# A change to a kernel

A Trainium2 kernel in raw Bass. Each change is traced through the code before it is run; then its result is given, and at the end why.

## The inputs

The reference program's inputs, by name, type and shape:

~~~text
x: float32 [4, 512, 256]
ctx_1024: float32 [4, 512, 256]
mask_SxS2_bk1: bool [512, 512]
L0_xattn_Wq: float32 [256, 256]
L0_xattn_bq: float32 [256]
L0_xattn_Wk: float32 [256, 256]
L0_xattn_bk: float32 [256]
L0_xattn_Wv: float32 [256, 256]
L0_xattn_bv: float32 [256]
L0_xattn_Wo: float32 [256, 256]
L0_xattn_bo: float32 [256]
L0_ffn_W1: float32 [8, 256, 1024]
L0_ffn_b1: float32 [8, 1024]
L0_ffn_W2: float32 [8, 1024, 256]
L0_ffn_b2: float32 [8, 256]
L0_ffn_Wr: float32 [256, 8]
L0_ffn_br: float32 [8]
L1_xattn_wq_w: float32 [256, 1024]
L1_xattn_wq_b: float32 [1024]
L1_xattn_wk_w: float32 [256, 1024]
L1_xattn_wk_b: float32 [1024]
L1_xattn_wv_w: float32 [256, 1024]
L1_xattn_wv_b: float32 [1024]
L1_xattn_mk: float32 [1, 128, 1024]
L1_xattn_mv: float32 [1, 128, 1024]
L1_xattn_wo_w: float32 [1024, 256]
L1_xattn_wo_b: float32 [256]
L1_ffn_qweights: int32 [6, 256, 256]
L1_ffn_scales: float32 [6, 256, 16]
L1_ffn_biases: float32 [6, 256]
L1_ffn_lora_a: float32 [6, 32, 256]
L1_ffn_lora_b: float32 [6, 256, 32]
L1_ffn_ln_gamma: float32 [3, 256]
L1_ffn_ln_beta: float32 [3, 256]
~~~

## The kernel

This version passes the check below. Parts that the changes do not touch are left out, as marked.

~~~python
from contextlib import ExitStack
import concourse.bass as bass
from concourse import mybir
F32 = mybir.dt.float32
F32R = mybir.dt.float32r
BF16 = mybir.dt.bfloat16
I32 = mybir.dt.int32
U32 = mybir.dt.uint32
U8 = mybir.dt.uint8
ALU = mybir.AluOpType
ACT = mybir.ActivationFunctionType
AX = mybir.AxisListType.X
P = 128
B, S, D = 4, 512, 256
# ... lines 15 to 27 left out
PAIRS = H1 // 2
KT1 = NT + 1
NLIN, LR, GROUP = 6, 32, 16
# ... lines 31 to 37 left out
class Count:
    def __init__(self, sem, per, before=0, first=0):
        self.sem, self.per, self.before, self.first = sem, per, before, first
# ... lines 41 to 47 left out
    def wait_apart(self, eng, b, n, met, at):
        value = self.at(b, n)
        if not isinstance(value, int):
            value = eng.to_reg(value)
        eng.wait_ge(met, at)
        eng.wait_ge(self.sem, value)
def attention0(nc, x_all, A, held):
    with ExitStack() as ctx:
# ... lines 56 to 99 left out
        STEPS = (("query", "score", "score", "times_v", "maximum"),
                 ("key", "maximum", "score", "maximum", "score", "maximum"),
                 ("maximum", "score", "maximum", "score", "times_v", "maximum"),
                 ("maximum", "score", "maximum", "score", "maximum"),
                 ("maximum", "score", "maximum", "score", "times_v", "maximum"),
                 ("maximum", "score", "maximum", "score", "maximum"),
                 ("score", "score", "turn", "times_v"),
                 ("sums", "score", "score", "rows"))
        PARTS = len(STEPS)
        N_MAX = G0 * NT
        def steps(g, j, ahead):
            for what in STEPS[j]:
                if what in ("query", "key") and (g % 2 or g and not ahead):
                    continue
                if what == "rows" and (g != 1 or not ahead):
# ... lines 115 to 117 left out
                if what in ("maximum", "turn") and g + 1 >= NG0 and not ahead:
                    continue
                yield what
        FILLS = {"query": 1, "key": 1, "maximum": 1, "turn": 1, "rows": NT, "sums": 1}
        DVE_FILLS = {"maximum": 1, "rows": NT, "sums": 1}
# ... lines 123 to 233 left out
        def _(act):
# ... lines 235 to 256 left out
            def turn(b, ahead):
                fill = Fill()
                for g in range(NG0):
                    for j in range(PARTS):
                        heads = 0
                        for what in steps(g, j, ahead):
# ... lines 263 to 269 left out
                            elif what == "score":
# ... lines 271 to 273 left out
                            elif what == "times_v" and j == 0 and g:
# ... lines 275 to 286 left out
        def _(dve):
# ... lines 288 to 325 left out
            def maximum(b, fill, i):
# ... lines 327 to 335 left out
            def normalize(b, fill, freed, g):
# ... lines 337 to 343 left out
            def turn(b, ahead):
                fill = Fill()
                freed = 0
                for g in range(NG0):
                    i = 0
                    for j in range(PARTS):
                        for what in steps(g, j, ahead):
                            freed += DVE_FILLS.get(what, 0)
                            if what == "maximum":
                                maximum(b, fill, i)
# ... lines 354 to 356 left out
                            elif what == "rows":
                                turned_rows(b, fill)
                            elif what == "sums":
                                normalize(b, fill, freed, g - 1)
# ... lines 361 to 368 left out
                normalize(b, fill, freed + 1, NG0 - 1)
# ... lines 370 to 407 left out
            for i in range(N_MAX):
                maximum(-1, fill, i)
# ... lines 410 to 415 left out
        def _(pe):
# ... lines 417 to 459 left out
            def maximum(b, banks, g, i):
# ... lines 461 to 474 left out
            def score(b, g, j, i):
# ... lines 476 to 487 left out
            def times_v(b, g, kt):
                exp_done.wait(pe, b, PARTS * g + 2 * kt + 2)
                if kt == 0 and g:
                    o_read.wait(pe, b, g)
                for i in range(G0):
                    h = G0 * g + i
                    mm = pe.matmul(p_o[SLOT * i:SLOT * (i + 1), :], v[:, kt, h, :],
                                   probs[:, (2 * kt + i // 2) % 4, i % 2, :], start=(kt == 0), stop=(kt == NT - 1))
                mm.then_inc(pv_done.sem, 1)
            def turn(b, ahead):
# ... lines 498 to 500 left out
                for g in range(NG0):
                    i = 0
                    for j in range(PARTS):
                        head = 0
                        for what in steps(g, j, ahead):
                            if what in ("query", "key"):
                                project(b, banks, g // 2 + 1, ("query", "key").index(what))
                            elif what == "maximum":
                                maximum(b, banks, g + 1, i)
# ... lines 510 to 512 left out
                            elif what == "score":
                                score(b, g, j, head)
                                head += 1
                            elif what == "times_v" and j:
                                times_v(b, g, j // 2 - 1)
                            elif what == "times_v" and g:
                                times_v(b, g - 1, NT - 1)
                            elif what == "sums":
                                spread_sums(b, banks, g - 1)
                            elif what == "rows":
                                turn_rows(b, banks)
                times_v(b, NG0 - 1, NT - 1)
# ... lines 525 to 548 left out
            for i in range(N_MAX):
                maximum(-1, banks, NG0, i)
# ... lines 551 to 571 left out
def mixture_attention1(nc, x_all, A, held):
    with ExitStack() as ctx:
# ... lines 574 to 595 left out
        probs = sb("probs", [P, KT1, 2, S])
# ... lines 597 to 599 left out
        e_xn_t = o_norm[:, 0:4].rearrange("p (u c) n -> p u c n", u=2)
        zeros = o_norm[:, 4:7].rearrange("p a n -> p (a n)")
        xn = o_norm[:, PAIRS - 2:PAIRS, :].rearrange("p a (t d) -> p (a t) d", d=D)
        v = sb("v", [P, 2, NT, 2 * P])
        scrap = sb("o_raw", [P, 2, S])
        o_raw = scrap
        v_rows = v[:].rearrange("p g t d -> p (g t d)")
        e_rows = v_rows[:, 0:RING * TT * D].rearrange("p (r t d) -> p r t d", r=RING, t=TT)
        rows_t = o_raw[:].rearrange("p a (c n) -> p a c n", c=DC)
        small = o_raw[:].rearrange("p a n -> p (a n)")
        before = small[:, 0:P]
        expert_id, one_hot, logits, shifted, e_exps = (
            small[:, P * i:P * (i + 1)].rearrange("p (t e) -> p t e", e=E) for i in range(1, 6))
        tile_id, past = (small[:, P * i:P * i + TILES * E].rearrange("p (t e) -> p t e", e=E) for i in range(6, 8))
        hidden = probs[:, NT].rearrange("p i (c n) -> p (i c) n", n=CT)
        small_2 = probs[:, NT].rearrange("p i n -> p (i n)")
        upto = small_2[:, 0:4 * N_TILES * E].rearrange("p (k t e) -> p k t e", k=2, e=E)
        place = small_2[:, 4 * N_TILES * E:5 * N_TILES * E].rearrange("p (t e) -> p t e", e=E)
        over, steps_of = (small_2[:, at:at + E * STEPS_OF].rearrange("p (e k) -> p e k", e=E)
                          for at in (5 * N_TILES * E, 5 * N_TILES * E + E * STEPS_OF))
        yb = sb("yb", [P, RING * (TT + 1) * D])
        y = yb[:, 0:RING * TT * D].rearrange("p (r t d) -> p r t d", r=RING, t=TT)
        b2 = yb[:, RING * TT * D:RING * (TT + 1) * D].rearrange("p (r d) -> p r d", r=RING)
        wo = yb[:, 0:PAIRS * D].rearrange("p (a d) -> p a d", d=D)
        slot, gate, owner = sb("slot", [P, N_TILES], U32), sb("gate", [P, N_TILES]), sb("owner", [P, TILES], I32)
        wr = sb("wr", [P, DC, E])
        br = sb("br", [P, E])
        ident = sb("ident", [P, P])
        ones = sb("ones", [P, P])
        minus_half = sb("minus_half", [P, NT])
        e_stats = sb("e_stats", [P, N_TILES, 6])
        e_mean_var = sb("e_mean_var", [P, N_TILES, 2])
        e_rstd = sb("e_rstd", [P, N_TILES])
        top = sb("top", [P, N_TILES])
        e_total = sb("e_total", [P, N_TILES])
        chosen = sb("chosen", [P, N_TILES])
        ends = sb("ends", [P, 2, 2 * E])
        first = sb("first", [P, E])
        slot_f = sb("slot_f", [P, N_TILES])
        owner_f = sb("owner_f", [P, TILES])
        b1 = sb("b1", [P, RING, FC])
        ctx_t = sb("ctx_t", [P, DC, S])
        xn_t = sb("xn_t", [P, DC, S])
        stats = sb("stats", [P, NT, 6])
        mean_var = sb("mean_var", [P, NT, 2])
        rstd = sb("rstd", [P, NT])
        hi = sb("hi", [P, 2, S], F32R)
        lo = sb("lo", [P, 2, S], F32R)
        mem_hl = sb("mem_hl", [P, 2, PAIRS, MEM], F32R)
        mem_h1 = sb("mem_h1", [ROWS, 2, PAIRS, MEM], F32R)
        mem_v = sb("mem_v", [P, HD])
        max_ctx = sb("max_ctx", [P, 2 * NT])
        max_mem = sb("max_mem", [P, 2 * NT])
        mx = sb("mx", [P, 2 * NT])
        neg_max = sb("neg_max", [2 * NT, P], F32R)
        recip = sb("recip", [P, S])
        p_s = ps("p_s", [P, 2, 2, S])
        p_os = ps("p_os", [P, 2, S])
        p_m = ps("p_m", [P, 2, S])
        p_o, p_sum = p_os[:, 0, :], p_os[:, 1, :]
        p_h = p_s[:].rearrange("p a i n -> p (a i) n")
        p_y = p_os
        p_t = p_m[:, 0, :].rearrange("p (c n) -> p c n", c=DC)
        p_l = p_m[:, 1, 0:N_TILES * E].rearrange("p (t e) -> p t e", e=E)
        p_rank, p_rank_sum = p_y[:, 0, 0:N_TILES * E], p_y[:, 1, 0:N_TILES * E]
        cleared, e_filled, e_consts, e_loaded = sem("cleared"), sem("e_filled"), sem("e_consts"), sem("e_loaded")
        e_stats_done, e_rstd_ready, e_xn_ready = sem("e_stats_done"), sem("e_rstd_ready"), sem("e_xn_ready")
        e_turned_rows, copied, l_full = sem("e_turned_rows"), sem("copied"), sem("l_full")
        shifted_ready, exps_ready, hot_ready = sem("shifted_ready"), sem("exps_ready"), sem("hot_ready")
        ranked, step_done = sem("ranked"), sem("step_done")
        slots_ready, owner_ready, scattered = sem("slots_ready"), sem("owner_ready"), sem("scattered")
        rows_in = [Count(sem(f"rows_in{r}"), 16) for r in range(RING)]
        w_in = [Count(sem(f"w_in{r}"), 64) for r in range(RING)]
        turned = Count(sem("turned"), RING)
        rows_t_ready = Count(sem("rows_t_ready"), RING)
        h_full = Count(sem("h_full"), RING * FC)
        h_ready = Count(sem("h_ready"), RING * FC)
        h_used = Count(sem("h_used"), RING * FC)
        y_ready = Count(sem("y_ready"), RING)
        y_stored = Count(sem("y_stored"), 16 * RING)
# ... lines 680 to 689 stand in the diff
                if what == "value" and (p % 2 or p == PAIRS - 2 and not ahead):
                    continue
                if what == "rows" and (p != PAIRS - 4 or not ahead):
                    continue
                if what == "out" and (p != 1 or not behind):
                    continue
                if not ahead and (what in ("query", "key") and p + BRING >= PAIRS
                                  or what in ("maximum", "turn") and p + RANK >= PAIRS):
                    continue
                yield what
        FILLS = {"query": 1, "key": 1, "maximum": 1, "turn": 1, "value": 1, "rows": NT, "out": 1}
        DVE_FILLS = {"maximum": 1, "value": 1, "rows": NT, "out": 1}
        def fills(kinds, last_p=PAIRS - 1, last_kt=KT1 - 1):
            return sum(kinds.get(w, 0) for p in range(last_p + 1) for kt in range(KT1)
                       if p < last_p or kt <= last_kt for w in steps(p, kt, True, True))
        BEFORE = NT + 2 * BRING + 2 + RANK * (PER_MAX + 1)
        DVE_BEFORE = NT + 2 + RANK * PER_MAX
        PER = fills(FILLS)
        FIRST = NT
        BASE, DVE_BASE = BEFORE - FIRST, DVE_BEFORE - FIRST
        assert PER % 2 == 0
        loaded, filled_s, prep = sem("loaded"), sem("filled"), sem("prep")
        k_first, q_first = sem("k_first"), [sem(f"q_first{p}") for p in range(BRING)]
        mem_in = sem("mem_in")
        ctx_in = Count(sem("ctx_in"), 16, first=1)
        stats_done = Count(sem("stats_done"), 3, first=1)
        rstd_ready = Count(sem("rstd_ready"), 1, first=1)
        xn_ready = Count(sem("xn_ready"), 1, first=1)
        biased = Count(sem("biased"), 1, first=1)
        m_full = Count(sem("m_full"), PER, BASE, first=1)
        m_free = Count(sem("m_free"), fills(DVE_FILLS), DVE_BASE, first=1)
        scaled = sem("scaled")
        hi_ready = Count(sem("hi_ready"), 2 * PAIRS, first=1)
        split_ready = Count(sem("split_ready"), 2 * PAIRS, first=1)
        stacked = Count(sem("stacked"), 16 * 6 * PAIRS, -16 * 6 * BRING, first=1)
        mx_ready = Count(sem("mx_ready"), PAIRS, first=1)
        nm_ready = Count(sem("nm_ready"), PAIRS, first=1)
        nm_in = Count(sem("nm_in"), 16 * PAIRS, first=1)
        s_full = Count(sem("s_full"), KT1 * PAIRS, first=1)
        exp_done = Count(sem("exp_done"), KT1 * PAIRS, first=1)
        pv_done = Count(sem("pv_done"), KT1 * PAIRS, first=1)
        tile_added = Count(sem("tile_added"), NT * PAIRS, first=1)
        summed = Count(sem("summed"), PAIRS, first=1)
        o_read = Count(sem("o_read"), PAIRS, first=1)
        sum_read = Count(sem("sum_read"), PAIRS, first=1)
        norm_ready = Count(sem("norm_ready"), PAIRS, first=1)
        OPENING = (("key", 0), ("values", 0), ("key", 1), ("values", 1), ("key", 2), ("rows", 0), ("query", 0), ("query", 1),
                   ("maxima", 0), ("query", 2), ("maxima", 1))
        OPENING_FILLS = {"values": 1, "rows": NT, "maxima": PER_MAX + 1}
        bqk_ready, wo_in = sem("bqk_ready"), sem("wo_in")
        block = ctx.enter_context(nc.Block())
        class Fill:
            def __init__(self, start=0):
                self.n = start
            def bank(self):
                self.n += 1
                return p_m[:, (BASE + self.n - 1) % 2, :]
        @block.sync
        def _(sp):
            sp.dma_start(wr[:], A["L0_wr"]).then_inc(e_loaded, 16)
            sp.dma_start(br[:], A["L0_br"].partition_broadcast(P)).then_inc(e_loaded, 16)
            for dst, src in ((xn_t[:].rearrange("p c n -> p (c n)"), A["L1_mk"]), (mem_v[:], A["L1_mv"])):
                sp.dma_start(dst, src).then_inc(loaded, 16)
            sp.dma_start(ctx_t[:], A["ctx_t"][0]).then_inc(ctx_in.sem, 16)
            sp.wait_ge(e_filled, 1)
            part = TILES * CT // ZERO_PARTS
            for i in range(ZERO_PARTS):
                sp.dma_start(A["x_slots"][i * part:(i + 1) * part, :].rearrange("(p r) d -> p (r d)", p=P),
                             zeros[:]).then_inc(cleared, 16)
            def load_weights(i, r):
                e = sp.value_load(owner[0:1, bass.ds(i * RING + r, 1)], min_val=0, max_val=E - 1)
                sp.dma_start(w1[:, r, :, :], A["L0_w1"][bass.ds(e, 1)].rearrange("o p c f -> p (o c) f"))\
                  .then_inc(w_in[r].sem, 16)
                sp.dma_start(b1[:, r, :], A["L0_b1"][bass.ds(e, 1)].rearrange("o p c -> p (o c)"))\
                  .then_inc(w_in[r].sem, 16)
                sp.dma_start(b2[:, r, :], A["L0_b2"][bass.ds(e, 1)].rearrange("o p d -> p (o d)"))\
                  .then_inc(w_in[r].sem, 16)
                sp.dma_start(w2[:, r, :, :], A["L0_w2"][bass.ds(e, 1)].rearrange("o p c d -> p (o c) d"))\
                  .then_inc(w_in[r].sem, 16)
            def load_rows(i, r):
# ... lines 770 to 830 left out
        def _(pool):
# ... lines 832 to 876 left out
            def add_tile(b, p, kt):
                if kt > 1:
                    tile_added.wait(pool, b, NT * p + kt - 1)
                pv_done.wait(pool, b, KT1 * p + kt + 1)
                pool.tensor_tensor(probs[:, kt], probs[:, kt - 1], probs[:, kt], ALU.add)\
                    .then_inc(tile_added.sem, 1)
            def turn(b, ahead):
                for p in range(PAIRS):
                    if ahead and p == PAIRS - 5:
                        invert_deviation(b)
                    for kt in range(1, KT1):
# ... lines 888 to 904 left out
        def _(act):
# ... lines 906 to 935 left out
            def exps(b, p, kt):
                s_full.wait(act, b, KT1 * p + kt + 1)
# ... lines 938 to 941 left out
                act.activation(probs[:, kt, :, :], p_s[:, (KT1 * p + kt) % 2, :, :], ACT.Exp).then_inc(exp_done.sem, 1)
            def read_output(b, p):
                pv_done.wait(act, b, KT1 * (p + 1))
                norm_ready.wait(act, b, p - 1)
                act.activation(o_raw[:, p % 2, :], p_o[:], ACT.Copy).then_inc(o_read.sem, 1)
            def turn(b, ahead, behind):
                fill = Fill(0 if behind else FIRST)
                for p in range(PAIRS):
                    for kt in range(KT1):
                        heads = 0
                        for what in steps(p, kt, ahead, behind):
# ... lines 953 to 959 left out
                            elif what == "score":
# ... lines 961 to 963 left out
                            elif what == "times_v" and kt == 0 and (p or behind):
# ... lines 965 to 990 left out
        def _(dve):
# ... lines 992 to 1079 left out
            def begin_norm(b):
                xb = x_all[:, bass.ds((b + 1) * NT, NT), :]
                for t in range(NT):
                    last = dve.bn_stats(stats[:, t, :], xb[:, t, :])
                last.then_inc(stats_done.sem, 1)
                stats_done.wait_apart(dve, b, 3 + 1, prep, 3)
                for t in range(NT):
                    last = dve.bn_aggr(mean_var[:, t, :], stats[:, t, :])
                last.then_inc(stats_done.sem, 1)
                stats_done.wait(dve, b, 3 + 2)
                dve.tensor_scalar(rstd[:], mean_var[:, :, 1], EPS, None, ALU.add).then_inc(stats_done.sem, 1)
            def end_norm(b):
                xb = x_all[:, bass.ds((b + 1) * NT, NT), :]
                rstd_ready.wait(dve, b, 1 + 1)
                for t in range(NT):
                    last = dve.tensor_scalar(xn[:, t, :], xb[:, t, :], mean_var[:, t, 0:1], rstd[:, t:t + 1],
                                             ALU.subtract, ALU.mult)
                last.then_inc(xn_ready.sem, 1)
            def turned_rows(b, fill):
                for t in range(NT):
                    m = fill.bank()
                    m_full.wait(dve, b, fill.n)
                    dve.tensor_copy(xn_t[:, :, P * t:P * (t + 1)],
                                    m[:, 0:D].rearrange("p (c n) -> p c n", c=DC)).then_inc(m_free.sem, 1)
            def values(b, fill, group, half):
                m = fill.bank()
                m_full.wait(dve, b, fill.n)
                cols = bv[:, 2 * P * (group % 4):2 * P * (group % 4 + 1)]
                dve.tensor_tensor(v[:, group % 2, 2 * half:2 * half + 2, :], m.rearrange("p (t d) -> p t d", t=2),
                                  cols.unsqueeze(1).broadcast_to([P, 2, 2 * P]), ALU.add).then_inc(m_free.sem, 1)
            def split(b, p, n, m):
                hi_ready.wait(dve, b, 2 * p + n + 1)
                if n == 0:
                    stacked.wait(dve, b, 16 * 6 * p)
                if isinstance(b, int) and b == 0 and p == BRING:
                    for landed in q_first:
                        dve.wait_ge(landed, 16 * 3)
                    dve.wait_ge(k_first, 16 * 3 * BRING)
                dve.scalar_tensor_tensor(out=lo[:, n, :], in0=m, scalar=bqk[:, n, p % PAIRS:p % PAIRS + 1],
                                         in1=hi[:, n, :].bitcast(F32), op0=ALU.add, op1=ALU.subtract)\
                   .then_inc(split_ready.sem, 1)
            def maximum(b, fill, i):
                m = fill.bank()
                m_full.wait(dve, b, fill.n)
                head, t = i // (NT + 1), i % (NT + 1)
                if t < NT:
                    dve.tensor_reduce(max_ctx[:, NT * head + t:NT * head + t + 1], m, AX, ALU.max)\
                       .then_inc(m_free.sem, 1)
                else:
                    dve.tensor_reduce(max_mem[:, NT * head:NT * (head + 1)],
                                      m.rearrange("p (t n) -> p t n", n=MEM), AX, ALU.max)\
                       .then_inc(m_free.sem, 1)
            def join_maxima(b, done):
                m_free.wait(dve, b, done)
                dve.tensor_tensor(mx[:], max_ctx[:], max_mem[:], ALU.max).then_inc(mx_ready.sem, 1)
            def turn_maxima(b, fill, p):
                m = fill.bank()
                m_full.wait(dve, b, fill.n)
                nm_in.wait(dve, b, 16 * p)
                dve.tensor_scalar(neg_max[:], m[0:2 * NT, 0:P], -1.0, None, ALU.mult)\
                   .then_inc(nm_ready.sem, 1)
            def normalize(b, p):
                norm_ready.wait(dve, b, p)
                summed.wait(dve, b, p + 1)
                dve.reciprocal(recip[:], p_sum[:]).then_inc(sum_read.sem, 1)
                sum_read.wait(dve, b, p + 1)
                o_read.wait(dve, b, p + 1)
                dve.tensor_tensor(o_norm[:, p % PAIRS, :], o_raw[:, p % 2, :], recip[:], ALU.mult).then_inc(norm_ready.sem, 1)
            def add_output(b, fill, t, back):
                m = fill.bank()
                if t == 0:
                    biased.wait(dve, b, 1 - back)
                m_full.wait(dve, b, fill.n)
                xb = x_all[:, bass.ds((b - back) * NT, NT), :]
                dve.tensor_tensor(xb[:, t, :], xb[:, t, :], m[:, 0:D], ALU.add).then_inc(m_free.sem, 1)
            def turn(b, ahead, behind):
                fill = Fill(0 if behind else FIRST)
                freed = 0 if behind else FIRST
                for p in range(PAIRS):
                    i = half = 0
# ... lines 1160 to 1166 stand in the diff
                            elif what == "maximum":
                                maximum(b, fill, i)
                                i += 1
                                if i == PER_MAX:
                                    join_maxima(b, freed)
                            elif what == "turn":
                                turn_maxima(b, fill, p + RANK)
                            elif what == "value":
                                values(b, fill, p // 2 + 1, half)
                                half += 1
                            elif what == "rows":
                                turned_rows(b, fill)
                            elif what in ("query", "key"):
                                split(b, p + BRING, ("query", "key").index(what), fill.bank())
                    if ahead and p == PAIRS - 6:
                        begin_norm(b)
                    if ahead and p == PAIRS - 5:
                        end_norm(b)
                if not ahead:
                    normalize(b, PAIRS - 1)
                    for t in range(NT):
                        add_output(b, fill, t, 0)
            def open_split(n, p, at, order, freed):
                if freed:
                    dve.wait_ge(*freed)
                m = fill.bank()
                hi_ready.wait(dve, -1, 2 * PAIRS + order + 1)
                dve.scalar_tensor_tensor(out=lo[:, at, :], in0=m, scalar=bqk[:, n, p:p + 1],
                                         in1=hi[:, at, :].bitcast(F32), op0=ALU.add, op1=ALU.subtract)\
                   .then_inc(split_ready.sem, 1)
            dve.wait_ge(mem_in, 16 * 3)
            fill = Fill(PER - BASE)
            for what, p in OPENING:
                if what == "key":
                    open_split(1, p, 1, p, (k_first, 16 * 3 * p) if p else None)
                elif what == "values":
                    values(-1, fill, 4, p)
                elif what == "rows":
                    combine(0)
                    dve.wait_ge(combined, NT)
                    begin_norm(-1)
                    end_norm(-1)
                    turned_rows(-1, fill)
                elif what == "query":
                    open_split(0, p, p % 2, BRING + p,
                               ((k_first, 16 * 3 * BRING) if p == 1 else (q_first[p - 2], 16 * 3)) if p else None)
                    if p == 0:
                        combine(1)
                    elif p == 1:
                        combine(2)
                        combine(3)
                        dve.wait_ge(combined, N_TILES)
                else:
                    for i in range(PER_MAX):
                        maximum(-1, fill, i)
                    join_maxima(-1, m_free.per - DVE_BASE + DVE_BEFORE - (RANK - 1 - p) * PER_MAX)
                    turn_maxima(-1, fill, PAIRS + p)
            turn(0, True, False)
            with dve.Fori(1, B - 1) as b:
                turn(b, True, True)
            turn(B - 1, False, True)
        @block.tensor
        def _(pe):
            def turn_tokens(u):
                pe.wait_ge(e_xn_ready, u + 1)
                if u >= 2:
                    pe.wait_ge(copied, u - 1)
                for t in range(NT):
                    for c in range(DC):
                        mm = pe.transpose(p_h[:, 2 * (u % 2) + c, P * t:P * (t + 1)],
                                          xn_all[:, NT * u + t, P * c:P * (c + 1)], ident[:])
                mm.then_inc(e_turned_rows, 1)
            def score_rows(u):
                pe.wait_ge(copied, u + 1)
                for t in range(NT):
                    for c in range(DC):
                        mm = pe.matmul(p_l[:, NT * u + t, :], e_xn_t[:, u % 2, c, P * t:P * (t + 1)], wr[:, c, :],
                                       start=(c == 0), stop=(c == DC - 1))
                mm.then_inc(l_full, 1)
            pe.wait_ge(e_consts, 1)
# ... lines 1247 to 1270 left out
                                h_ready.wait(pe, i, n - 3)
                            for k in range(DC):
                                mm = pe.matmul(p_h[:, c % 4, 0:CT], w1[:, r, k, P * c:P * (c + 1)],
                                               rows_t[:, r % 2, k, :], start=(k == 0), stop=(k == DC - 1))
                            mm.then_inc(h_full.sem, 1)
                        if c >= 2:
                            d = c - 2
                            h_ready.wait(pe, i, FC * r + d + 1)
                            if d == 0 and r:
                                y_ready.wait(pe, i, r)
                            for t in range(TT):
                                mm = pe.matmul(p_y[:, t, 0:D], hidden[:, d % 4, P * t:P * (t + 1)], w2[:, r, d, :],
                                               start=(d == 0), stop=(d == FC - 1))
                            mm.then_inc(h_used.sem, 1)
                y_ready.wait(pe, i, RING)
            class Banks(Fill):
                def __init__(self, b, start=0, freed=0):
                    super().__init__(start)
                    self.b, self.freed, self.readers = b, freed, []
                def free(self, count=m_free, n=None):
                    if len(self.readers) >= 2:
                        before, at = self.readers[-2]
                        before.wait(pe, self.b, at)
                    if n is None:
                        self.freed += 1
                        n = self.freed
                    self.readers.append((count, n))
                    return self.bank()
            def done(mm):
                mm.then_inc(m_full.sem, 1)
            def turn_rows(b, banks):
                xn_ready.wait(pe, b, 1 + 1)
                for t in range(NT):
                    m = banks.free()
                    for c in range(DC):
                        mm = pe.transpose(m[:, c * P:(c + 1) * P], xn[:, t, c * P:(c + 1) * P], ident[:])
                    done(mm)
            def project(b, banks, p, n):
                m = banks.free(split_ready, 2 * p + n + 1)
                if p == PAIRS:
                    if n == 0:
                        m_free.wait(pe, b, banks.freed)
                    else:
                        ctx_in.wait(pe, b, 16 + 16)
                w, src = ((wq, xn_t), (wk, ctx_t))[n]
                at = P * (p % PAIRS)
                for c in range(DC):
                    mm = pe.matmul(m, w[:, c, at:at + P], src[:, c, :], start=(c == 0), stop=(c == DC - 1))
                done(mm)
            def values(b, banks, group, half):
                m = banks.free()
                at = 2 * P * (group % 4)
                for i in range(2):
                    t = 2 * half + i
                    for c in range(DC):
                        mm = pe.matmul(m[:, 2 * P * i:2 * P * (i + 1)], ctx_t[:, c, P * t:P * (t + 1)],
                                       wv[:, c, at:at + 2 * P], start=(c == 0), stop=(c == DC - 1))
                done(mm)
            def maximum(b, banks, p, i):
                head, t = i // (NT + 1), i % (NT + 1)
                s = 2 * (p % HELD) + head
                m = banks.free()
                if i == 0:
                    if not isinstance(b, int) or b >= 0:
                        stacked.wait(pe, b, 16 * 6 * (p + 1))
                if i == 0 and isinstance(b, int) and (b < 0 or b == 0 and p == RANK):
                    pe.wait_ge(k_first, 16 * 3 * BRING)
                    pe.wait_ge(q_first[p % PAIRS], 16 * 3)
                if t < NT:
                    done(pe.matmul(m, q_hh[:, s, P * t:P * (t + 1)], k_hl[:, s, :], start=True, stop=True))
                else:
                    for t in range(NT):
                        mm = pe.matmul(m[:, MEM * t:MEM * (t + 1)], q_hh[:, s, P * t:P * (t + 1)],
                                       mem_hl[:, head, p % PAIRS, :], start=True, stop=True)
                    done(mm)
            def turn_maxima(b, banks, p):
                m = banks.free(nm_ready, p + 1)
                mx_ready.wait(pe, b, p + 1)
                done(pe.transpose(m[0:2 * NT, 0:P], mx[:], ident[:]))
            def score(b, p, kt, i):
                n = KT1 * p + kt
                if kt == 0 and i == 0:
                    nm_in.wait(pe, b, 16 * (p + 1))
                if n >= 2 and i == 0:
                    exp_done.wait(pe, b, n - 1)
                s = 2 * (p % HELD) + i
                if kt < NT:
                    first, second = (t[:, s, P * kt:P * (kt + 1)] for t in (k_hl, k_h1))
                else:
                    first, second = (t[:, i, p, :] for t in (mem_hl, mem_h1))
                pe.matmul(p_s[:, n % 2, i, :], first, q_hh[:, s, :], start=True, stop=False)
                mm = pe.matmul(p_s[:, n % 2, i, :], second, q_lm[:, s, :], start=False, stop=True)
                if i == 1:
                    mm.then_inc(s_full.sem, 1)
            def times_v(b, p, kt):
                exp_done.wait(pe, b, KT1 * p + kt + 1)
                if kt == 0:
                    o_read.wait(pe, b, p)
                for i in range(2):
                    if kt < NT:
                        vh = v[:, p // 2 % 2, kt, P * (p % 2) + DK * i:P * (p % 2) + DK * (i + 1)]
                    else:
                        vh = mem_v[:, P * (p % PAIRS) + DK * i:P * (p % PAIRS) + DK * (i + 1)]
                    mm = pe.matmul(p_o[DK * i:DK * (i + 1), :], vh, probs[:, kt, i, :],
                                   start=(kt == 0), stop=(kt == KT1 - 1))
                mm.then_inc(pv_done.sem, 1)
            def total(b, p):
                tile_added.wait(pe, b, NT * (p + 1))
                sum_read.wait(pe, b, p)
                for i in range(2):
                    mm = pe.matmul(p_sum[DK * i:DK * (i + 1), :], ones[:, 0:DK], probs[:, NT, i, :], start=True, stop=True)
                mm.then_inc(summed.sem, 1)
            def project_out(b, banks, t):
                m = banks.free()
                if t == 0:
                    norm_ready.wait(pe, b, 0)
                for p in range(PAIRS):
                    mm = pe.matmul(m[:, 0:D], o_norm[:, p, P * t:P * (t + 1)], wo[:, p, :],
                                   start=(p == 0), stop=(p == PAIRS - 1))
                done(mm)
            def turn(b, ahead, behind):
                nm_ready.wait(pe, b, RANK)
                banks = Banks(b) if behind else Banks(b, FIRST, FIRST)
                m_free.wait(pe, b, banks.freed)
                for p in range(PAIRS):
                    i = half = 0
                    for kt in range(KT1):
                        head = 0
                        for what in steps(p, kt, ahead, behind):
                            if what in ("query", "key"):
                                project(b, banks, p + BRING, ("query", "key").index(what))
                            elif what == "maximum":
                                maximum(b, banks, p + RANK, i)
                                i += 1
                            elif what == "turn":
                                turn_maxima(b, banks, p + RANK)
                            elif what == "score":
# ... lines 1408 to 1416 stand in the diff
                            elif what == "total" and (p or behind):
                                total(b, p - 1)
                            elif what == "out":
                                project_out(b, banks, kt - 1)
# ... lines 1421 to 1427 stand in the diff
                assert not ahead or (banks.n == m_full.per and banks.freed == m_free.per)
            def open_project(n, p, order):
                m = banks.free(split_ready, 2 * PAIRS + order + 1)
                w, src = ((wq, xn_t), (wk, ctx_t))[n]
                for c in range(DC):
                    mm = pe.matmul(m, w[:, c, P * p:P * (p + 1)], src[:, c, :], start=(c == 0), stop=(c == DC - 1))
                done(mm)
            pe.wait_ge(held.loaded, held.LOADS)
            pe.wait_ge(mem_in, 16 * 3)
            pe.wait_ge(scaled, 1)
            ctx_in.wait(pe, -1, 16 + 16)
            banks = Banks(-1, m_full.per - BASE, m_free.per - DVE_BASE)
            for what, p in OPENING:
                if what == "key":
                    open_project(1, p, p)
                elif what == "values":
                    values(-1, banks, 4, p)
                elif what == "rows":
                    turn_rows(-1, banks)
                elif what == "query":
                    if p == 0:
                        m_free.wait(pe, -1, banks.freed)
                    open_project(0, p, BRING + p)
                else:
                    for i in range(PER_MAX):
                        maximum(-1, banks, PAIRS + p, i)
                    turn_maxima(-1, banks, PAIRS + p)
            pe.wait_ge(wo_in, 16)
            turn(0, True, False)
            with pe.Fori(1, B - 1) as b:
                turn(b, True, True)
            turn(B - 1, False, True)
def feed_forward1(nc, x_all, A, held):
    with ExitStack() as ctx:
        def sb(name, shape, dt=F32):
            return ctx.enter_context(nc.sbuf_tensor("f1_" + name, shape, dt))
        def ps(name, shape, dt=F32):
            return ctx.enter_context(nc.psum_tensor("f1_" + name, shape, dt))
        def sem(name):
            return ctx.enter_context(nc.semaphore("f1_" + name))
        BLOCKS = NLIN // 2
        quant = sb("quant", [P, NLIN, DC, D], I32)
        scale = sb("scale", [P, NLIN, DC, D])
        lora_a, lora_b = sb("lora_a", [LR, NLIN, D]), sb("lora_b", [LR, NLIN, D])
        w = sb("w", [P, NLIN, DC, D])
        bias = sb("bias", [P, NLIN, D])
        gamma, beta = sb("gamma", [P, BLOCKS, DC]), sb("beta", [P, BLOCKS, DC])
        ident = sb("ident", [P, P])
        minus_half = sb("minus_half", [P, NT])
        h = sb("h", [P, B, NT, D])
        h_t = sb("h_t", [P, B, DC, S])
        y = sb("y", [P, B, NT, D])
        y_t = sb("y_t", [P, B, DC, S])
        stats = sb("stats", [P, B, NT, 6])
        mean_var = sb("mean_var", [P, B, NT, 2])
        rstd = sb("rstd", [P, B, NT])
        p_t = ps("p_t", [P, 2, DC, S])
        p_y = ps("p_y", [P, 2, NT, D])
        STEPS = [(blk, second, u) for blk in range(BLOCKS) for second in range(2) for u in range(B)]
        FIRST_LOADS, LOADS = 16 * 4, 16 * 5
        cleared, consts, first_in, loaded = sem("cleared"), sem("consts"), sem("first_in"), sem("loaded")
        dequant, lora_full, w_ready = sem("dequant"), sem("lora_full"), sem("w_ready")
        stats_done, rstd_ready = sem("stats_done"), sem("rstd_ready")
        h_ready, y_ready = sem("h_ready"), sem("y_ready")
        t_full, t_read, lin_full, lin_read = sem("t_full"), sem("t_read"), sem("lin_full"), sem("lin_read")
        biased, joined, stored = sem("biased"), sem("joined"), sem("stored")
        block = ctx.enter_context(nc.Block())
        def norms_before(blk, u):
            return B * (blk + 1) + u
        @block.sync
        def _(sp):
            for dst, src in ((lora_a[:], A["f1_la"]), (lora_b[:], A["f1_lb"]), (quant[:, 0], A["f1_q"][:, 0]),
                             (scale[:, 0], A["f1_scale"][:, 0])):
                sp.dma_start(dst, src).then_inc(first_in, 16)
            sp.dma_start(bias[:].rearrange("p l d -> p (l d)"), A["f1_bias"].partition_broadcast(P)).then_inc(loaded, 16)
            for dst, src in ((gamma[:], A["f1_gamma"]), (beta[:], A["f1_beta"]), (quant[:, 1:], A["f1_q"][:, 1:]),
                             (scale[:, 1:], A["f1_scale"][:, 1:])):
                sp.dma_start(dst, src).then_inc(loaded, 16)
            for u in range(B):
                sp.wait_ge(lin_read, len(STEPS) - B + u + 1)
# ... lines 1508 to 1511 left out
        def _(pool):
# ... lines 1513 to 1527 left out
            for blk in range(BLOCKS):
# ... lines 1529 to 1533 left out
            for u in range(B):
                pool.wait_ge(biased, B * (BLOCKS - 1) + u + 1)
# ... lines 1536 to 1550 left out
        def _(dve):
# ... lines 1552 to 1587 left out
            for k, (blk, second, u) in enumerate(STEPS):
# ... lines 1589 to 1596 left out
                if blk < BLOCKS - 1:
# ... lines 1598 to 1656 left out
def lay_out(inputs):
    import numpy as np
    a = {k: np.asarray(v) for k, v in inputs.items()}
    def rows(w):
# ... lines 1661 to 1664 left out
    out["mask"] = np.ascontiguousarray(np.stack([rows(mask), rows(np.ascontiguousarray(mask.T))], axis=1))
    turned = lambda w: w.reshape(-1, 4, 4, DH0).transpose(0, 1, 3, 2).reshape(-1, D)
    out["L0_wq"] = rows(turned(a["L0_xattn_Wq"].T))
    out["L0_wk"] = rows(turned(a["L0_xattn_Wk"].T))
    wv = np.zeros((D, H0, SLOT), np.float32)
    wv[:, :, :DH0] = a["L0_xattn_Wv"].T.reshape(D, H0, DH0)
    out["L0_wv"] = rows(wv.reshape(D, H0 * SLOT))
# ... lines 1672 to 1677 left out
    out["L0_wo"] = rows(wo.reshape(H0 * SLOT, D))
# ... lines 1679 to 1681 left out
    out["L0_wr"] = rows(a["L0_ffn_Wr"])
# ... lines 1683 to 1688 left out
    for k in "qk":
        out["L1_w" + k] = rows(paired(a[f"L1_xattn_w{k}_w"]))
    out["L1_wv"] = rows(a["L1_xattn_wv_w"])
    out["L1_wo"] = rows(a["L1_xattn_wo_w"])
# ... lines 1693 to 1726 left out
~~~

## The check

Each version is built for the chip and then run in the instruction-level simulator with its race detector on. The run must end, and the outputs must be finite and agree with the reference within bounds. A version can fail by a data race, a semaphore race, a deadlock, NaN or inf, wrong values, a read of memory that it has not written, or a refusal by the build. The simulator fills memory that was never written with NaN and refuses most reads of bytes that still belong to an earlier tile.

## Change 1, to the kernel above

~~~diff
--- before.py
+++ after.py
@@ -680,10 +680,11 @@
         gathered = [sem(f"gathered{u}") for u in range(B)]
         combined = sem("combined")
         STEPS = (("query", "score", "score", "key", "times_v"),
-                 ("out", "score", "score", "value", "maximum", "maximum", "times_v", "maximum"),
-                 ("out", "maximum", "score", "score", "maximum", "value", "times_v", "maximum"),
-                 ("out", "maximum", "score", "score", "maximum", "times_v", "maximum", "rows"),
-                 ("out", "maximum", "total", "score", "turn", "score", "times_v"))
+                 ("out", "score", "maximum", "value", "maximum", "score", "maximum"),
+                 ("out", "maximum", "score", "value", "maximum", "score", "maximum", "times_v"),
+                 ("out", "maximum", "score", "maximum", "score", "rows", "maximum", "times_v"),
+                 ("out", "maximum", "total", "score", "turn", "score", "normalize"))
+        BLOCKS = {0: (3, 4), 2: (0, 1), 3: (2,)}
         PER_MAX = 2 * (NT + 1)
         def steps(p, kt, ahead, behind):
             for what in STEPS[kt]:
@@ -1160,7 +1161,7 @@
                     for kt in range(KT1):
                         for what in steps(p, kt, ahead, behind):
                             freed += DVE_FILLS.get(what, 0)
-                            if what == "times_v" and kt == 4 and (p or behind):
+                            if what == "normalize" and (p or behind):
                                 normalize(b, p - 1)
                             elif what == "out":
                                 add_output(b, fill, kt - 1, 1)
@@ -1408,9 +1409,11 @@
                                 score(b, p, kt, head)
                                 head += 1
                             elif what == "times_v" and kt:
-                                times_v(b, p, kt - 1)
+                                for k in BLOCKS[kt]:
+                                    times_v(b, p, k)
                             elif what == "times_v" and (p or behind):
-                                times_v(b, p - 1, KT1 - 1)
+                                for k in BLOCKS[kt]:
+                                    times_v(b, p - 1, k)
                             elif what == "value":
                                 values(b, banks, p // 2 + 1, half)
                                 half += 1
@@ -1421,7 +1424,8 @@
                             elif what == "rows":
                                 turn_rows(b, banks)
                 if not ahead:
-                    times_v(b, PAIRS - 1, KT1 - 1)
+                    for k in BLOCKS[0]:
+                        times_v(b, PAIRS - 1, k)
                     total(b, PAIRS - 1)
                     for t in range(NT):
                         project_out(b + 1, banks, t)
~~~

### Trace

1. The hunks, in order.
   - Hunk 1 reorders `STEPS`. `maximum`, `value` and `rows` move inside their kt and a step `normalize` is added. `times_v` leaves kt 1 and kt 4. New table `BLOCKS = {0: (3, 4), 2: (0, 1), 3: (2,)}`. Touched: fill order on the two `p_m` banks, `probs`, `v`, `p_o`.
   - Hunk 2 makes DVE call `normalize(b, p - 1)` on the new step instead of on `times_v` at kt 4.
   - Hunk 3 makes PE call `times_v` once per entry of `BLOCKS[kt]`, for p at kt 2 and 3 and for p-1 at kt 0.
   - Hunk 4 makes the tail of the last turn run k = 3, 4 for pair PAIRS-1.

2. Step counts. Old `maximum` per kt: 3, 3, 3, 1 over kt 1..4. New: 3, 3, 3, 1. The sum is 10 = `PER_MAX = 2 * (NT + 1)` with NT = 4. `score` is twice per kt, `value` is in kt 1 and 2, `rows` in kt 3, `out` in kt 1..4, `turn` in kt 4, as before. `normalize` is in neither fill table. So `PER`, `m_free.per` and every `fills(kinds, last_p, last_kt)`, which cuts only at a kt boundary, are unchanged. The parity assert and the closing assert on `banks.n` hold.

3. Does each engine still name the same `p_m` bank? `Fill.bank` uses `(BASE + self.n - 1) % 2`. PE and DVE walk the same `steps`, and both change together. At p = 4, kt 3 the sequence is out (filtered at p = 4), maximum, maximum, four row fills, maximum on both. `Banks.free` waits for `readers[-2]`, the reader of the bank being reused, whatever its kind. The Activation branches for query and key are only partly printed, but those steps stay in kt 0 and the fill totals per kt are unchanged.

4. Is each block multiplied once, in order? For p: kt 2 gives (p,0), (p,1); kt 3 gives (p,2); next kt 0 gives (p,3), (p,4). kt 1 and 4 have no `times_v`, so `BLOCKS[kt]` has no missing key. With p = 0 and `behind` false, kt 0 does nothing. `pv_done` rises 5p+1 to 5p+5 in kt order, so `KT1 * p + kt + 1` still names the right block. The start flag is on kt 0 and stop on kt 4. In the last turn (7,3), (7,4) come from hunk 4. No block is lost or doubled.

5. The new call `times_v(b, -1, 3)` at p = 0 uses the `v` branch. Is the index right for p = -1? `p // 2 % 2` = 1 and `p % 2` = 1; pair 7 gives 3 % 2 = 1 and 1. It is the same slot and half. Its wait has n = -5 + 3 + 1 = -1, hence 39 for b = 1 with 40 per turn, if `Count.at` is linear. The body of `at` is left out, but `norm_ready.wait(act, b, p - 1)` with p = -1 already passes -2. The value is sound.

6. `v` reuse is the riskiest access, since (p-1,3) moved later. At even p, `values` writes slot (p//2+1) % 2, last read by pairs p-2 and p-1. At p = 2: group 2 goes to slot 0, whose last reader is (1,3), now in kt 0 of p = 2. The first value fill is in kt 1, later on PE, and DVE writes `v` only after `m_full.wait(dve, b, fill.n)` for it. The Trainium skill's TensorE page says matmuls start and complete in program order, so that increment covers the read by (1,3). At p = 0 of b = 1, slot 1 is last read by times_v(-1,3) in kt 0, again before kt 1. At p = 6, slot 0 is last read by (5,3) at kt 0 of p = 6. All are ordered.

7. `v` read after write: the group written at even p, kt 1 and 2, is first read at p+2, kt 2. Many `banks.free` calls in between wait on later `m_free` counts. Group 1, filled at p = 0, is first read by (2,0). Closed by `before.wait(pe, self.b, at)`.

8. `probs` has one buffer per kt. Pool's add of (p,kt) follows `pv_done.wait(pool, b, KT1 * p + kt + 1)`, so the raw block is multiplied before it is overwritten. Activation may write `probs[kt]` for p+1 only after the adds have read it. Its waits are in left-out lines 938 to 941. What they must protect, the Pool read of `probs[kt]` by add kt+1, and for kt 4 the read by `total`, follows `pv_done` in both orders. An exp of (p+1,2) overwrites block 2 after add 3 of p, which follows pv of (p,3), now at kt 0 of p+1.

9. Can that form a cycle? PE scores wait for exp n-2. At p = 3: score (3,0) needs exp (2,3); then (2,3), (2,4) need exp (2,4), whose likely wait is `total(1)`, issued in kt 4 of p = 2 before score (2,4). Then score (3,1) needs exp (2,4). Score (3,2) needs exp (3,0), which needs at most add 1 of p = 2, from pv (2,1) at kt 2 of p = 2. Score (3,4) needs exp (3,2), hence add 3 of p = 2, whose pv was issued at kt 0. (3,0), (3,1) at kt 2 need exps (3,0), (3,1), both scored. `total(2)` needs four adds of p = 2, pv (2,4) at kt 0. There is no backward edge. Pool lines 888 to 904 are left out; the only block delayed past a kt 0 is (p,3), and it now sits beside (p,4), which was already there.

10. `p_o` bank: (p,0) waits `o_read.wait(pe, b, p)`. Activation's `read_output(p-1)` hangs on the `times_v` step at kt 0, which remains, and waits pv 5p, issued by PE in kt 0 without needing that read. The exp of (p,0) and the key copy precede it on Activation. PE reaches (p,0) at kt 2. No bank conflict, no cycle.

11. `normalize(p-1)` keeps its place, last in kt 4 on DVE. PE runs `total(p-1)` earlier in kt 4, and `norm_ready` counts are unchanged. `project_out` at p = 1 reads `o_norm` of the previous b before normalize(0) overwrites it, since DVE's `add_output` at kt 4 waits for its fill. `sum_read` orders p_sum.

12. A `maximum` between two heads of a score: the second head has no wait and uses its own bank `p_s[:, n % 2, i]`. The maximum waits on DVE, which at kt 1..3 waits only on `m_full`. At kt 4 the `turn` fill waits on `mx_ready`, issued after the tenth maximum, before DVE's normalize. The first maximum moves ahead of the second head at kt 1; its `stacked` count belongs to pair p+2, projected at p-1. The lines that issue those DMAs are left out, yet nothing printed ties them to score (p,1).

13. `rows` ahead of the last maximum at p = 4: `xn_ready` comes from `end_norm` after p = 3. `xn_t` was last read by query 7 in kt 0 of p = 4, before the row fills. The next query, at p = 5, waits `m_free` at `banks.freed`, which covers the rows. `ctx_t` reads by `value` keep kt 1 and 2, so a reload bound to a kt count stays safe.

14. Weighing: no printed line yields a fault. The riskiest access is DVE's write of `v` against the delayed read by times_v (p-1,3), closed by `m_full.wait(dve, b, fill.n)` with kt 0 before kt 1 on PE. The residue of doubt is in the unseen Activation, Pool and SP waits. The forecast is a pass.

Verdict before the run: it passes the check (chance of passing: 86 in 100).

### Result

The version failed with a data race.

~~~text
PsumBankConflict: PSUM bank conflict (core 0): PE WRITE(a1_p_s) and the earlier Activation READ(a1_p_s) both use PSUM bank 0, partitions 0-31, and nothing orders them: the earlier instruction is Activation instruction #374 and engine PE is only synchronized with Activation instructions through #373.
Prior Instruction I-4125 : ACT Activation wait:S[a1_tile_added]>=28 out=[dt.float32@a1_probs_set+3072:[[5120, 128], [1, 1024]]] in=[dt.float32@a1_p_s_set:[[2048, 128], [1, 1024]], 0, 1, 0] func=ActivationFunctionType.Exp  update:S[a1_exp_done]++1
Current Instruction I-7529 :  PE Matmult wait:S[a1_nm_in]>=R[PE_tmp_7526] out=[dt.float32@a1_p_s_set:[[2048, 128], [1, 512]]] in=[dt.float32r@a1_q_hh_set:[[4096, 128], [1, 512]], dt.float32r@a1_k_hl_set:[[4096, 128], [1, 128]]] start_tensor_calc=True stop_tensor_calc=False tile_size=(128, 128) tile_position=(0, 0) 
~~~

## Trying a fix

PE's write to `p_s` bank 0 is unordered against Activation's earlier read, instruction #374. Output offset 3072 is 3 * 1024, so that read is an exp with kt = 3; the `tile_added` count 28 = NT * 7 makes it likely (7,3) of the first turn, n = 38. PE's `nm_in` wait in a register puts its matmul at kt 0 inside the loop; at p = 0, n is 0, so `if n >= 2` skips the exp wait. Before, `times_v` at kt 4 waited for exp (7,3) before that score. Dropping `times_v` from kt 4 defers that wait past the score. The repair must supply that wait on later turns: `score` owns the bank. Score n = 1 stays covered by `times_v(b, -1, 4)`.

~~~diff
--- before.py
+++ after.py
@@ -1353,5 +1353,5 @@
                 if kt == 0 and i == 0:
                     nm_in.wait(pe, b, 16 * (p + 1))
-                if n >= 2 and i == 0:
+                if i == 0 and (n >= 2 or not isinstance(b, int) or b > 0):
                     exp_done.wait(pe, b, n - 1)
                 s = 2 * (p % HELD) + i
~~~

For n = 0 in turn b the wait becomes 40 * b - 1, which counts exp (7,3) of the previous turn; turn 0 still skips it. That exp needs only scores and multiplications already issued, so no cycle should form. The offset -1 is one that `times_v(b, -1, 3)` already builds. The remaining risk is a second fault in later turns, where left-out Activation, Pool and SP waits may have leaned on the old order. Chance of passing: 85 in 100.

The patched version passed the check.

The run confirms the missing `exp_done` wait as the fault; the patched version was not run on a chip. The patch cures it: from the second turn on, score n = 0 waits for the exp that read its bank. The wait it also adds at n = 1 repeats one that `times_v(b, -1, 4)` already made. No part of the change is given up. The try's sentence that this exp needs only scores and multiplications leaves out Pool: the message shows the exp waiting for `a1_tile_added` to reach 28, the adds of pair 6. Those adds follow multiplications already issued, so they close no cycle. The value 40 * b - 1 assumes a linear `Count.at`, whose lines are left out.

## Why change 1 failed

A PSUM bank may be rewritten only after its last reader, also across turns. Before the change, PE's `times_v(b, 7, 3)` supplied that order as a side effect.

A run on a chip could go wrong if the two accesses overlap in time. The Trainium skill's PSUM page says a TensorE write and a ScalarE read together in one bank and quadrant raise `PSUM_COLLISION`, and that the reader mostly gets wrong data. The matmul could also replace scores not yet read.

The trace in hindsight. Step 9 went wrong. It states "PE scores wait for exp n-2" and uses this only for pairs 2 and 3, looking for a cycle. It never evaluates `if n >= 2 and i == 0:` at n = 0 or 1, and never asks what orders a score there. Step 1's list of what is touched already leaves out `p_s`, whose reuse the moved waits helped to order.

Step 5 did cross the turn boundary for `times_v(b, -1, 3)`, but checked only its `v` slot and half and that its own wait target, 39, was sound. It did not ask what that wait had protected at its old place. Step 12 looked at `p_s[:, n % 2, i]` and settled only that the two heads differ in bank. Its claim that DVE waits only on `m_full` at kt 1 to 3 is also inexact: at p = 1, kt 1, `add_output` first waits on `biased`. That slip has no part in this fault.

The printed order shows the fault: `STEPS[0]` puts both scores before `times_v`, and PE has by then waited only for 38, in `times_v(7,2)` and `score(7,4)`. Step 14's "no printed line yields a fault" and its confinement of doubt to unseen Activation, Pool and SP waits were therefore false, since the missing wait is on printed PE lines.

To carry over. When an instruction that carries a wait is moved later, list what else that wait was ordering. Above all, check the first trips of the next turn, where a guard such as `n >= 2` skips the explicit wait.
